# A change to a kernel

A Trainium2 kernel in raw Bass. Each change is traced through the code before it is run; then its result is given, and at the end why.

## The inputs

The reference program's inputs, by name, type and shape:

~~~text
x: float32 [3125, 128]
src: int32 [100000]
dst: int32 [100000]
edge_weight: float32 [100000]
edge_weight1: float32 [100000, 1]
L0_gnn_W1: float32 [128, 128]
L0_gnn_W2: float32 [128, 128]
L0_gnn_w_ih: float32 [384, 256]
L0_gnn_w_hh: float32 [384, 128]
L0_gnn_b_ih: float32 [384]
L0_gnn_b_hh: float32 [384]
L1_gnn_alpha_logits: float32 [4]
L2_gnn_Wq_w: float32 [128, 256]
L2_gnn_Wq_b: float32 [256]
L2_gnn_Wk_w: float32 [128, 256]
L2_gnn_Wk_b: float32 [256]
L2_gnn_Wo_w: float32 [1280, 128]
L2_gnn_Wo_b: float32 [128]
L3_gnn_msg_w1: float32 [257, 128]
L3_gnn_msg_b1: float32 [128]
L3_gnn_msg_w2: float32 [128, 128]
L3_gnn_msg_b2: float32 [128]
L3_gnn_upd_w1: float32 [256, 128]
L3_gnn_upd_b1: float32 [128]
L3_gnn_upd_w2: float32 [128, 128]
L3_gnn_upd_b2: float32 [128]
~~~

## The kernel

This version passes the check below. Parts that the changes do not touch are left out, as marked.

~~~python
import concourse.bass as bass
from concourse import mybir
from contextlib import ExitStack
F32 = mybir.dt.float32
F16 = mybir.dt.float16
BF16 = mybir.dt.bfloat16
I32 = mybir.dt.int32
ALU = mybir.AluOpType
ACT = mybir.ActivationFunctionType
AX = mybir.AxisListType
N = 3125
E = 100000
D = 128
B = 125
# ... lines 15 to 18 left out
TE = 128
CT = 7
# ... lines 21 to 29 left out
PANELS = 5
# ... lines 31 to 35 left out
CHUNKS = [(c, min(512, N - c)) for c in range(0, N, 512)]
GROUPS = [(g, min(4, NB - g)) for g in range(0, NB, 4)]
class Counter:
    def __init__(self, eng):
        self.eng = eng
# ... lines 41 to 45 left out
class Chain:
    def __init__(self, eng, sem):
        self.eng, self.sem, self.n = eng, sem, 0
    def __call__(self, ins):
        self.n += 1
        ins.then_inc(self.sem, 1)
        self.eng.wait_ge(self.sem, self.n)
class Phase:
# ... lines 54 to 59 left out
    def __exit__(self, *a):
        done = self.ctx.__exit__(*a)
# ... lines 62 to 67 left out
    def sb(self, name, shape, dt=F32):
        return self.ctx.enter_context(self.nc.sbuf_tensor(f"{self.name}_{name}", shape, dt))
    def ps(self, name="ps"):
        return self.ctx.enter_context(self.nc.psum_tensor(f"{self.name}_{name}", [128, 8, 512], F32))
    def sem(self, name):
        sem = self.nc.alloc_semaphore(f"{self.name}_{name}")
        self.sems.append(sem)
        return sem
def bc(ap, n):
    return ap.unsqueeze(2).to_broadcast([ap.shape[0], ap.shape[1], n])
SPLIT = ((0, 112), (112, B))
LANDED = 16 * len(SPLIT)
def by_parts(eng, out, in_, sem):
    for p0, p1 in SPLIT:
        eng.dma_start(out[p0:p1], in_[p0:p1]).then_inc(sem, 16)
# ... lines 83 to 88 left out
        self.eng, self.g = eng, g
# ... lines 90 to 95 left out
    def range(self, i):
        for r, val in zip(self.now, self.regs[i]):
            self.eng.reg_mov(r, val)
        return [self.eng.snap(r, min_val=0, max_val=E // TE + 1) for r in self.now]
def setup_phase(nc, g, io):
    with Phase(nc, "setup") as ph:
# ... lines 102 to 111 left out
        ones = ph.sb("ones", [128, 128])
# ... lines 113 to 118 left out
        ps = ph.ps()
        s_pad = ph.sem("pad")
        s_in = ph.sem("in")
        s_x = ph.sem("x")
        s_const = ph.sem("const")
        s_f = ph.sem("f")
        s_tr = ph.sem("tr")
        s_diag = ph.sem("diag")
        s_copied = ph.sem("copied")
        s_bc = ph.sem("bc")
        s_lim = ph.sem("lim")
        s_row = ph.sem("row")
        s_d = ph.sem("d")
        norm = Norm(ph, g.x, g.h)
        block = ph.ctx.enter_context(nc.Block())
        @block.scalar
        def _(a):
            norm.scalar(a)
        full = E // TE
        rows, tail = full - 128 * (CT - 1), E - full * TE
        @block.sync
        def _(sp):
            by_parts(sp, g.x, io["x"].rearrange("(b p) d -> p b d", p=B), s_x)
            sp.wait_ge(s_pad, 4)
            for r, a in zip(raw, (io["dst"], io["src"], io["w"], io["ea"])):
                sp.dma_start(r[:, 0:CT - 1, :],
                             a[0:128 * (CT - 1) * TE].rearrange("(c q p) -> q c p", q=128, p=TE)).then_inc(s_in, 16)
                sp.dma_start(r[0:rows, CT - 1, :],
                             a[128 * (CT - 1) * TE:full * TE].rearrange("(q p) -> q p", p=TE)).then_inc(s_in, 16)
                sp.dma_start(r[rows:rows + 1, CT - 1, 0:tail],
                             a[full * TE:E].rearrange("(q p) -> q p", q=1)).then_inc(s_in, 16)
        @block.gpsimd
        def _(pool):
# ... lines 152 to 154 left out
            pool.memset(g.ident[:], 0.0).then_inc(s_const, 1)
# ... lines 156 to 169 left out
            pool.memset(ones[:], 1.0).then_inc(s_const, 1)
            pool.memset(g.h[:, :, D:D + 1], 1.0).then_inc(s_const, 1)
        @block.tensor
        def _(pe):
# ... lines 174 to 176 left out
            for i, a in enumerate((dst_q, src_q, raw[2], raw[3])):
                for c in range(CT):
                    last = pe.transpose(ps[:, 2 * i + c // 4, (c % 4) * 128:(c % 4) * 128 + 128], a[:, c, :], g.ident[:])
                last.then_inc(s_tr, 1)
# ... lines 181 to 190 left out
            last.then_inc(s_row, 1)
        @block.vector
        def _(v):
            do = Chain(v, s_d)
            v.wait_ge(s_x, LANDED)
# ... lines 196 to 207 left out
            v.wait_ge(s_tr, 4)
# ... lines 209 to 247 left out
            v.wait_ge(s_row, 1)
            v.tensor_copy(g.bounds[:], ps[0:1, 4, 0:256])
class Norm:
    SQUARES = 18
    SCALED = 10
    def __init__(self, ph, x, out):
# ... lines 254 to 261 left out
        self.s_done = [ph.sem(f"norm{i}") for i in range(2)]
    def wait(self, eng):
        for sem in self.s_done:
            eng.wait_ge(sem, 1)
    def vector(self, v):
# ... lines 267 to 270 left out
        v.tensor_scalar(m[:], m[:], -1.0 / D, None, ALU.mult).then_inc(self.s_mean, 1)
# ... lines 272 to 276 left out
        v.tensor_scalar(var[:], var[:], 1.0 / D, EPS, ALU.mult, ALU.add).then_inc(self.s_v, 1)
# ... lines 278 to 295 left out
def build_phase(nc, g, dr, io, w):
    with Phase(nc, "build") as ph:
# ... lines 298 to 304 left out
        ps = ph.ps()
# ... lines 306 to 315 left out
        s_tr = ph.sem("tr")
        s_moved = [ph.sem(f"moved{i}") for i in range(2)]
        s_n1 = ph.sem("n1")
        s_n1c = ph.sem("n1c")
        s_sum = ph.sem("sum")
# ... lines 321 to 325 left out
        block = ph.ctx.enter_context(nc.Block())
        NG = len(GROUPS)
        COUNT = 3
        FINISH = 2
        EVEN, ODD = (NG + 1) // 2, NG // 2
# ... lines 331 to 340 left out
        def staging(eng, w, j, parity, d, rounds_done):
            eng.wait_ge(s_free[1], rounds_done)
            if j == 0 and d is not None:
                eng.wait_ge(s_n1, d)
                eng.wait_ge(s_sumadd, d)
# ... lines 346 to 348 left out
        def move_transposed(eng, copy, odd, d, x, after=lambda i: None):
            eng.wait_ge(s_adjout, d * LANDED + 1)
            for i in range(odd, NG, 2):
                b0, n = GROUPS[i]
                eng.wait_ge(s_tr, d * NG + (i + 1))
                copy(adj_t[:, b0 * B:(b0 + n) * B], ps[0:B, TURN[x][i], 0:n * B]).then_inc(s_moved[odd], 1)
# ... lines 355 to 369 left out
        def _(v):
# ... lines 371 to 384 left out
            def row_sums(d, parity):
# ... lines 386 to 388 left out
                v.tensor_reduce(rowsum[:], adj[parity][:], AX.X, ALU.add).then_inc(s_sum, 1)
                v.wait_ge(s_sum, d + 1)
                v.tensor_tensor(g.wsum_src[:], g.wsum_src[:], rowsum[:], ALU.add).then_inc(s_sumadd, 1)
# ... lines 392 to 416 left out
        def _(pe):
            rounds = Counter(pe)
            ahead = windows_ahead(pe)
            pe.sem_inc(s_n1, 1)
            for s in range(2):
                pe.sem_inc(s_half[s], 1)
                pe.sem_inc(s_free[s], 1)
            def products(bank, start):
                n = rounds.next()
                for s in range(2):
                    pe.wait_ge(s_ready[s], n)
                    pe.wait_ge(s_scaled[s], n)
                    for k in (0, COUNT, 1, 2):
                        col = 0
                        for off, c0, c1 in PIECES[k == COUNT]:
                            opens = start and s == 0 and ((k == 0) or (off == 2))
                            last = pe.matmul(ps[0:B, bank + off, c0:c1], left[s][:, k, 0:B],
                                             right[s][:, col:col + c1 - c0], start=opens, stop=False,
                                             skip_group_check=True)
                            col += c1 - c0
                        if k == COUNT:
                            last.then_inc(s_half[s], 1)
                    last.then_inc(s_free[s], 1)
            def finish(d, x, parity, load_next):
# ... lines 441 to 443 left out
                for i, (b0, n) in enumerate(GROUPS):
# ... lines 445 to 450 left out
                    last.then_inc(s_tr, 1)
# ... lines 452 to 481 left out
        def _(a):
            rounds = Counter(a)
            ahead = windows_ahead(a)
            a.sem_inc(s_n1c, 1)
            def scaled(t, w, j, first):
                n = rounds.next()
                for s in range(2):
# ... lines 489 to 492 left out
                    a.activation(left[s][:, 2, :], left[s][:, COUNT, :], ACT.Copy,
                                 scale=g.wpart[2][:, at]).then_inc(s_scaled[s], 1)
            def staged(w, j, parity, d, rounds_done):
# ... lines 496 to 501 left out
                for k, (off, c0, c1) in enumerate(PIECES[1]):
                    last = a.activation(flat[:, col:col + c1 - c0], ps[0:B, bank + off, c0:c1], ACT.Copy,
                                        accum_out=g.winsum[:, bass.ds(w * 2 + k, 1)])
                    col += c1 - c0
                last.then_inc(s_staged, 1)
            def finish(d, x, between):
                move_transposed(a, lambda out, in_: a.activation(out, in_, ACT.Copy), 1, d, x)
                between()
                a.wait_ge(s_n1, d + 2)
                a.activation(g.n1[:, bass.ds(d, 1), :].rearrange("p a k -> p (a k)"), ps[0:B, 7, 0:D + 1],
                             ACT.Copy).then_inc(s_n1c, 1)
            def block_of(d, parity):
                def between(w, j):
                    before_window(w, j, d, parity, staged, a.snap(rounds.reg))
                    if j == FINISH and parity is None:
# ... lines 517 to 521 left out
            with a.Fori(0, NB // 2) as pair:
# ... lines 523 to 528 left out
        def _(pool):
            def unstage(w, j):
                pool.wait_ge(s_staged, w + 1)
                pool.sem_inc(s_tick, 1)
# ... lines 533 to 536 left out
            def block_of(d, first):
                if not first:
                    pool.wait_ge(s_cntout, d * 2 * LANDED)
# ... lines 540 to 542 left out
                pool.sem_inc(s_cnt, 1)
            pool.sem_inc(s_unstaged, 1)
            block_of(0, True)
            with pool.Fori(1, NB) as d:
                block_of(d, False)
        @block.sync
        def _(sp):
            load_gate_weights(sp, io, w, s_weights)
            sp.sem_inc(s_adjout, 1)
            with sp.Fori(0, NB) as d:
                built, moved = sp.snap(d + 1), [sp.snap(d * n + n) for n in (EVEN, ODD)]
                sp.wait_ge(s_cnt, built)
                sp.sem_inc(s_tick, 1)
                for i in range(2):
                    by_parts(sp, dr.cnt[i, bass.ds(d, 1), :, :].rearrange("a p n -> p (a n)"),
                             cnt[i][:].rearrange("p h k -> p (h k)"), s_cntout)
                for sem, n in zip(s_moved, moved):
                    sp.wait_ge(sem, n)
                    sp.sem_inc(s_tick, 1)
                by_parts(sp, dr.adj_t[bass.ds(d, 1), :, :].rearrange("a p n -> p (a n)"), adj_t[:], s_adjout)
            sp.wait_ge(s_cntout, NB * 2 * LANDED)
            sp.wait_ge(s_adjout, NB * LANDED + 1)
            sp.wait_ge(s_weights, 7 * 16)
class Obj:
    pass
def program(nc, io, out):
    ctx = ExitStack()
    Phase.used.clear()
    with ctx:
        def sb(name, shape, dt=F32):
            return ctx.enter_context(nc.sbuf_tensor(name, shape, dt))
        g, dr, w = Obj(), Obj(), Obj()
        dr.cnt = nc.dram_tensor("cnt_panels", (2, NB, B, N), BF16, kind="Internal").ap()
        dr.adj_t = nc.dram_tensor("adj_rows", (NB, B, N), F32, kind="Internal").ap()
        dr.table = nc.dram_tensor("src_table", (N, D), F32, kind="Internal").ap()
        g.x = sb("x", [B, NB, D])
        g.h = sb("h", [B, NB, D + 1])
        g.ident = sb("ident", [128, 128])
# ... lines 581 to 590 left out
        with ExitStack() as gates:
# ... lines 592 to 596 left out
            w.bih = sb_gates("w_bih", [3, 3 * D])
            w.bhh = sb_gates("w_bhh", [3, 3 * D])
            w.alpha = sb_gates("w_alpha", [B, 4])
            with ExitStack() as building:
                def sb_build(name, shape, dt=F32):
                    return building.enter_context(nc.sbuf_tensor(name, shape, dt))
                g.key_id = sb_build("key_id", [128, KEVEN], F16)
                g.key = sb_build("key", [128, NT])
                g.win_base = sb_build("win_base", [128, NW])
                g.lane = sb_build("lane", [128, NT])
                g.wpart = [sb_build(f"wpart{i}", [128, NT]) for i in range(3)]
                setup_phase(nc, g, io)
                build_phase(nc, g, dr, io, w)
            gate_and_propagation(nc, g, dr, io, w)
        attention_and_messages(nc, g, dr, io, out)
def bias_rows(nc, g, io, w, ph):
    n = g.bias_rows.shape[1]
    left, part, kept = (ph.sb(name, [3, n]) for name in ("bias_left", "bias_part", "bias_kept"))
    cut = ph.sb("bias_cut", [3, n], BF16)
    s_bin = ph.sem("bin")
    s_bias = ph.sem("bias")
    def run(pool):
        for at, name in ((BIAS_QK, "Wq_b"), (BIAS_QK + HEADS * D, "Wk_b"), (BIAS_MESSAGE, "mb1")):
            k = D if name == "mb1" else HEADS * D
            pool.dma_start(left[:, at:at + k],
                           io[name].rearrange("(a k) -> a k", a=1).to_broadcast([3, k])).then_inc(s_bin, 16)
        do = Chain(pool, s_bias)
        do(pool.tensor_copy(left[:, 0:3 * D], w.brow[:]))
        do(pool.tensor_copy(left[:, 3 * D:4 * D], w.bhh[:, 2 * D:3 * D]))
        pool.wait_ge(s_bin, 48)
        for i in range(3):
            do(pool.tensor_copy(cut[:], left[:]))
            do(pool.tensor_copy(part[:], cut[:]))
            if i < 2:
                do(pool.tensor_tensor(left[:], left[:], part[:], ALU.subtract))
            do(pool.tensor_scalar(part[:], part[:], g.ident[0:3, i:i + 1], None, ALU.mult))
            do(pool.tensor_copy(kept[:], part[:]) if i == 0 else
               pool.tensor_tensor(kept[:], kept[:], part[:], ALU.add))
        do(pool.tensor_copy(g.bias_rows[:], kept[:]))
    return run
def spmm_t_phase(nc, g, dr, name, y_in, y, hops, scale=None, alpha=None, aside=None,
                 normed=False):
    R = 5
# ... lines 640 to 660 stand in the diff
        if beside:
# ... lines 662 to 679 stand in the diff
                with sp.Fori(0, STEPS) as o:
                    for i in range(R):
                        sp.wait_ge(s_used[i], sp.snap(hop * STEPS + o + 1))
# ... lines 683 to 748 stand in the diff
    for j, b in enumerate(blocks):
        last = pe.transpose(ps[:, bank, j * B:(j + 1) * B], in_(b), ident[0:B, 0:B])
    last.then_inc(sem, 1)
def load_gate_weights(sp, io, w, sem):
    for out, in_ in ((w.sides[0], io["W1"]), (w.sides[1], io["W2"]),
                     (w.ih, io["w_ih"].rearrange("(t p) k -> p t k", p=128)),
                     (w.hh, io["w_hh"].rearrange("(t p) k -> p t k", p=128)),
                     (w.bih, io["b_ih"].rearrange("(a k) -> a k", a=1).to_broadcast([3, 3 * D])),
                     (w.bhh, io["b_hh"].rearrange("(a k) -> a k", a=1).to_broadcast([3, 3 * D])),
                     (w.alpha, io["alpha"].rearrange("(a k) -> a k", a=1).to_broadcast([B, 4]))):
        sp.dma_start(out[:], in_).then_inc(sem, 16)
def weights_phase(nc, g, io, w):
    with Phase(nc, "gruw") as ph:
        wih_t = ph.sb("wih_t", [128, 2, 3 * D])
        ps = ph.ps()
        s_tr = ph.sem("tr")
        s_c = ph.sem("c")
        s_m = ph.sem("m")
        s_d = ph.sem("d")
        block = ph.ctx.enter_context(nc.Block())
        @block.tensor
        def _(pe):
            for i in range(2):
                for t in range(3):
                    last = pe.transpose(ps[:, i, t * D:(t + 1) * D], w.ih[:, t, i * D:(i + 1) * D], g.ident[:])
                last.then_inc(s_tr, 1)
            for t in range(3):
                last = pe.transpose(ps[:, 2, t * D:(t + 1) * D], w.hh[:, t, :], g.ident[:])
            last.then_inc(s_tr, 1)
            pe.wait_ge(s_c, 3)
            for i in range(2):
                last = pe.matmul(ps[:, 3 + i, 0:3 * D], w.sides[i][:], wih_t[:, i, :], start=True, stop=True)
            last.then_inc(s_m, 1)
        @block.vector
        def _(v):
            v.wait_ge(s_tr, 3)
            for i in range(2):
                v.tensor_copy(wih_t[:, i, :], ps[:, i, 0:3 * D]).then_inc(s_c, 1)
            v.tensor_copy(w.whh_t[:], ps[:, 2, 0:3 * D]).then_inc(s_c, 1)
            do = Chain(v, s_d)
            do(v.tensor_tensor(w.brow[:, 0:2 * D], w.bih[:, 0:2 * D], w.bhh[:, 0:2 * D], ALU.add))
            do(v.tensor_copy(w.brow[:, 2 * D:3 * D], w.bih[:, 2 * D:3 * D]))
            v.wait_ge(s_m, 1)
            for i in range(2):
                v.tensor_copy(w.m[:, i, :], ps[:, 3 + i, 0:3 * D])
            do(v.tensor_reduce(w.sums[:, 0:1], w.alpha[:], AX.X, ALU.max))
            v.tensor_scalar(w.alpha[:], w.alpha[:], w.sums[:, 0:1], None, ALU.subtract).then_inc(s_c, 1)
            v.wait_ge(s_c, 5)
            do(v.tensor_reduce(w.sums[:, 0:1], w.alpha[:], AX.X, ALU.add))
            do(v.reciprocal(w.sums[:, 1:2], w.sums[:, 0:1]))
            do(v.tensor_scalar(w.alpha[:], w.alpha[:], w.sums[:, 1:2], None, ALU.mult))
            for sums, out in ((g.wsum_src[:], w.r_src[:]), (g.n1[:, :, D], w.r_dst[:])):
                do(v.tensor_scalar(w.pos[:], sums, 0.0, None, ALU.is_gt))
                do(v.tensor_tensor(out, sums, w.pos[:], ALU.mult))
                do(v.tensor_scalar(w.neg[:], w.pos[:], -1.0, 1.0, ALU.mult, ALU.add))
                do(v.tensor_tensor(out, out, w.neg[:], ALU.add))
                do(v.reciprocal(out, out))
                do(v.tensor_tensor(out, out, w.pos[:], ALU.mult))
            do(v.tensor_tensor(g.n1[:, :, 0:D], g.n1[:, :, 0:D], bc(w.r_dst[:], D), ALU.mult))
        @block.scalar
        def _(a):
            a.wait_ge(s_c, 4)
            a.activation(w.alpha[:], w.alpha[:], ACT.Exp).then_inc(s_c, 1)
def gru_phase(nc, g, w, n2):
    with Phase(nc, "gru") as ph:
        tr = [ph.sb(f"tr{i}", [D, N]) for i in range(3)]
        rz = ph.sb("rz", [B, NB, 2 * D])
        t = ph.sb("t", [B, NB, D])
        ones = ph.sb("ones", [3, B], BF16)
        ps = ph.ps()
        s_one = ph.sem("one")
        s_tr = ph.sem("tr")
# ... lines 821 to 826 left out
        block = ph.ctx.enter_context(nc.Block())
        jobs = [(i, b0, n) for i in range(3) for b0, n in GROUPS]
# ... lines 829 to 831 left out
        def _(pe):
            for k, (i, b0, n) in enumerate(jobs):
                if k >= 8:
                    pe.wait_ge(s_c[k % 2], (k - 8) // 2 + 1)
                transposed(pe, ps, k % 8, lambda b: srcs[i][:, b, 0:D], g.ident, range(b0, b0 + n), s_tr)
            pe.wait_ge(s_c[0], even)
            pe.wait_ge(s_c[1], odd)
            pe.wait_ge(s_one, 1)
            for b in range(NB):
# ... lines 841 to 844 left out
                pe.matmul(ps[0:B, p, 0:3 * D], tr[0][:, at], w.m[:, 0, :], start=True, stop=False)
                pe.matmul(ps[0:B, p, 0:3 * D], tr[1][:, at], w.m[:, 1, :], start=False, stop=False)
                pe.matmul(ps[0:B, p, 0:2 * D], tr[2][:, at], w.whh_t[:, 0:2 * D], start=False, stop=False)
                pe.matmul(ps[0:B, p, 0:3 * D], ones[:], g.bias_rows[:, 0:3 * D], start=False, stop=True)
                pe.matmul(ps[0:B, q, 0:D], tr[2][:, at], w.whh_t[:, 2 * D:3 * D], start=True, stop=False)
                pe.matmul(ps[0:B, q, 0:D], ones[:], g.bias_rows[:, 3 * D:4 * D], start=False, stop=True).then_inc(s_g, 1)
        @block.scalar
        def _(a):
            for k, (i, b0, n) in enumerate(jobs):
                if k % 2 == 0:
                    a.wait_ge(s_tr, k + 1)
                    a.activation(tr[i][:, b0 * B:(b0 + n) * B], ps[:, k % 8, 0:n * B], ACT.Copy).then_inc(s_c[0], 1)
            for b in range(NB):
                a.wait_ge(s_g, b + 1)
                a.activation(rz[:, b, :], ps[0:B, 2 * (b % 3), 0:2 * D], ACT.Sigmoid).then_inc(s_sig, 1)
            a.wait_ge(s_t, NB)
            a.activation(t[:], t[:], ACT.Tanh).then_inc(s_nn, 1)
        @block.vector
        def _(v):
            v.memset(ones[:], 1.0).then_inc(s_one, 1)
            for k, (i, b0, n) in enumerate(jobs):
                if k % 2 == 1:
                    v.wait_ge(s_tr, k + 1)
                    v.tensor_copy(tr[i][:, b0 * B:(b0 + n) * B], ps[:, k % 8, 0:n * B]).then_inc(s_c[1], 1)
            do = Chain(v, s_d)
            for b in range(NB):
                v.wait_ge(s_sig, b + 1)
                do(v.tensor_tensor(t[:, b, :], rz[:, b, 0:D], ps[0:B, 2 * (b % 3) + 1, 0:D], ALU.mult))
                v.tensor_tensor(t[:, b, :], t[:, b, :], ps[0:B, 2 * (b % 3), 2 * D:3 * D], ALU.add).then_inc(s_t, 1)
            v.wait_ge(s_nn, 1)
            do(v.tensor_tensor(rz[:, :, 0:D], g.h[:, :, 0:D], t[:], ALU.subtract))
            do(v.tensor_tensor(rz[:, :, 0:D], rz[:, :, 0:D], rz[:, :, D:2 * D], ALU.mult))
            do(v.tensor_tensor(g.x[:], g.x[:], t[:], ALU.add))
            do(v.tensor_tensor(g.x[:], g.x[:], rz[:, :, 0:D], ALU.add))
def query_key_phase(nc, g, io, a2):
    with Phase(nc, "qk") as ph:
        h_t = ph.sb("h_t", [D, N])
# ... lines 882 to 886 left out
        ones = ph.sb("ones", [B, 1])
        onerow = ph.sb("onerow", [3, B], BF16)
        ksum = ph.sb("ksum", [D, HEADS])
        ps = ph.ps()
        s_in = ph.sem("in")
        s_one = ph.sem("one")
        s_wo = ph.sem("wo")
        s_tr = ph.sem("tr")
# ... lines 895 to 906 left out
        norm = Norm(ph, g.x, g.h)
        block = ph.ctx.enter_context(nc.Block())
# ... lines 909 to 911 left out
        def _(sp):
            for i, n in enumerate(("Wq", "Wk")):
                sp.dma_start(wqk[:, i, :], io[n + "_w"]).then_inc(s_in, 16)
            sp.dma_start(a2.wo[:], io["Wo_w"].rearrange("(t p) k -> p t k", p=D)).then_inc(s_wo, 16)
            sp.dma_start(a2.wob[:], io["Wo_b"].rearrange("(a k) -> a k", a=1).to_broadcast([B, D])).then_inc(s_wo, 16)
            sp.wait_ge(s_wo, 32)
        @block.tensor
        def _(pe):
            norm.wait(pe)
# ... lines 921 to 925 left out
            pe.wait_ge(s_one, 2)
# ... lines 927 to 956 left out
        def _(a):
            norm.scalar(a)
            for k, (b0, n) in enumerate(GROUPS):
                if k % 2 == 0:
                    a.wait_ge(s_tr, k + 1)
                    a.activation(h_t[:, b0 * B:(b0 + n) * B], ps[:, k, 0:n * B], ACT.Copy).then_inc(s_c[0], 1)
# ... lines 963 to 974 left out
            for k, (h, b0, n) in enumerate(jobs):
                if k % 2 == 0:
                    a.wait_ge(s_qt, k + 1)
                    a.activation(a2.qs_t[:, h, b0 * B:(b0 + n) * B], ps[:, k % 4, 0:n * B], ACT.Copy).then_inc(s_qtc[0], 1)
        @block.vector
        def _(v):
            do = Chain(v, s_d)
            v.memset(ones[:], 1.0).then_inc(s_one, 1)
            v.memset(onerow[:], 1.0).then_inc(s_one, 1)
            norm.vector(v)
            norm.wait(v)
            for k, (b0, n) in enumerate(GROUPS):
                if k % 2 == 1:
                    v.wait_ge(s_tr, k + 1)
# ... lines 989 to 996 left out
            for i, t, b0, b1 in ((1, a2.ks, 0, NB), (0, q, 0, HALF), (0, q, HALF, NB)):
                heads = t[:, b0:b1, :].rearrange("p b (h k) -> p (b h) k", h=HEADS)
                v.tensor_tensor(heads, heads, bc(inv[:, i, b0:b1, :].rearrange("p b h -> p (b h)"), D),
                                ALU.mult).then_inc(s_unit, 1)
# ... lines 1001 to 1012 left out
def term_phase(nc, g, dr, a2, k, last_term, panels):
    with Phase(nc, f"term{k}") as ph:
        R = 2
# ... lines 1016 to 1018 left out
        NG = len(GROUPS)
# ... lines 1020 to 1027 left out
        ps = ph.ps()
        s_most = ph.sem("most")
        s_flag = ph.sem("flag")
        s_tr = ph.sem("tr")
        s_tc = ph.sem("tc")
        s_y = ph.sem("y")
        s_yc = ph.sem("yc")
        s_kv = ph.sem("kv")
        s_part = [ph.sem(f"part{p}") for p in range(3)]
        s_rest = [ph.sem(f"rest{p}") for p in range(2)]
        s_vs = ph.sem("vs")
        s_row = ph.sem("row")
        s_d = ph.sem("d")
        block = ph.ctx.enter_context(nc.Block())
# ... lines 1042 to 1045 left out
            def _(sp):
                for i in range(EARLY):
                    by_parts(sp, panels.buf[i][:], dr.cnt[0, i, :, :], panels.s_in[i])
        @block.tensor
        def _(pe):
            def project(i, b0, n):
                pe.wait_ge(s_tc, 2 * i + 2)
# ... lines 1053 to 1059 left out
                last.then_inc(s_y, 1)
            if k == 0:
                pe.transpose(ps[0:1, 7, W:W + B], a2.most[:], g.ident[0:B, 0:B]).then_inc(s_most, 1)
# ... lines 1063 to 1069 left out
            if not last_term:
# ... lines 1071 to 1078 left out
                last.then_inc(s_row, 1)
        @block.scalar
        def _(a):
            for i in range(NG):
                b0, n = GROUPS[i]
                for h in range(HEADS):
                    a.wait_ge(s_tr, 2 * i + h + 1)
                    if i >= 2:
                        a.wait_ge(s_y, i - 1)
                    a.activation(t_t[:, 2 * (i % 2) + h, 0:n * B], ps[:, 2 * (i % 2) + h, 0:n * B],
                                 ACT.Copy, accum_out=by_group[:, h, i:i + 1]).then_inc(s_tc, 1)
                if i < CUTS:
                    a.activation(a2.xp[:, cut(i), 0, 0:W], a2.t[:, cut(i), 0:W], ACT.Copy).then_inc(s_part[0], 1)
                for p in (1, 2):
                    if 0 <= i - p < CUTS:
                        a.wait_ge(s_rest[p - 1], i - p + 1)
                        a.activation(a2.xp[:, cut(i - p), p, 0:W], rest[(i - p) % R][:], ACT.Copy).then_inc(s_part[p], 1)
        @block.gpsimd
        def _(pool):
            if k == 0:
                pool.memset(a2.xp[:, :, 0, W:W + 1], 1.0)
        @block.vector
        def _(v):
            do = Chain(v, s_d)
            def add_projection(i):
                b0, n = GROUPS[i]
                v.wait_ge(s_y, i + 1)
# ... lines 1106 to 1108 left out
                else:
                    v.tensor_tensor(a2.y[:, b0:b0 + n, :], a2.y[:, b0:b0 + n, :], blocks, ALU.add).then_inc(s_yc, 1)
            for i in range(NG + 1):
                if i < CUTS:
                    v.wait_ge(s_part[0], i + 1)
                    if i >= R:
                        v.wait_ge(s_part[2], i - R + 1)
# ... lines 1116 to 1130 left out
            if not last_term:
                v.wait_ge(s_tc, HEADS * NG)
# ... lines 1133 to 1138 left out
                v.sem_inc(s_vs, 1)
                v.wait_ge(s_kv, 1)
                v.tensor_copy(a2.kv[:], ps[:, 6, 0:W])
                v.wait_ge(s_row, 1)
                do(v.tensor_copy(a2.vsum[:], ps[0:3, 7, 0:W]))
            else:
                v.wait_ge(s_yc, NG)
                do(v.tensor_tensor(a2.y[:], a2.y[:], a2.wob[:].unsqueeze(1).to_broadcast([B, NB, D]), ALU.add))
                do(v.scalar_tensor_tensor(g.x[:], a2.y[:], 1.0 / HEADS, g.x[:], ALU.mult, ALU.add))
def count_phase(nc, g, dr, a2, k, panels):
    R = PANELS
    STEPS = NB // R
    W = HEADS * D
    lo = D if k == 0 else 0
    with Phase(nc, f"count{k}") as ph:
        panel = panels.buf + [ph.sb(f"panel{i}", [B, N], BF16) for i in range(EARLY, R)]
        s_in = panels.s_in
        ps = ph.ps()
        s_zero = ph.sem("zero")
        s_used = [ph.sem(f"used{i}") for i in range(R)]
        s_added = [ph.sem(f"added{i}") for i in range(R)]
        s_tick = ph.sem("tick")
        block = ph.ctx.enter_context(nc.Block())
        @block.gpsimd
        def _(pool):
            pool.memset(a2.t[:], 0.0).then_inc(s_zero, 1)
        @block.sync
        def _(sp):
            nparts = sp.value_load(a2.nparts[0:1, 0:1], min_val=1, max_val=2)
            for i in range(EARLY, R):
                by_parts(sp, panel[i][:], dr.cnt[0, i, :, :], s_in[i])
            rows = dr.cnt.rearrange("q a p n -> (q a) p n")
            with sp.Fori(1, nparts * STEPS) as step:
                for i in range(R):
                    sp.wait_ge(s_used[i], step)
                    sp.sem_inc(s_tick, 1)
                    by_parts(sp, panel[i][:], rows[bass.ds(step * R + i, 1), :, :]
                             .rearrange("a p n -> p (a n)"), s_in[i])
        @block.tensor
        def _(pe):
            nparts = pe.value_load(a2.nparts[0:1, 0:1], min_val=1, max_val=2)
            rounds = Counter(pe)
            for i in range(R):
                pe.sem_inc(s_added[i], 1)
            with pe.Fori(0, nparts):
                with pe.Fori(0, STEPS):
                    n = rounds.next()
                    landed = pe.snap(n * LANDED)
                    for i in range(R):
# ... lines 1188 to 1195 left out
                        last.then_inc(s_used[i], 1)
        @block.vector
        def _(v):
            nparts = v.value_load(a2.nparts[0:1, 0:1], min_val=1, max_val=2)
            rounds = Counter(v)
            v.wait_ge(s_zero, 1)
            with v.Fori(0, nparts):
                with v.Fori(0, STEPS) as o:
                    n = rounds.next()
                    used = n
                    for i in range(R):
                        at = a2.t[:, bass.ds(o * R + i, 1), lo:W + 1].rearrange("p a k -> p (a k)")
                        v.wait_ge(s_used[i], used)
                        v.tensor_tensor(at, at, ps[0:B, i, lo:W + 1], ALU.add).then_inc(s_added[i], 1)
def combine_phase(nc, g, a2, k):
    W = HEADS * D
    with Phase(nc, f"comb{k}") as ph:
# ... lines 1213 to 1215 left out
        ps = ph.ps()
        s_one = ph.sem("one")
# ... lines 1218 to 1220 left out
        block = ph.ctx.enter_context(nc.Block())
        K = 8
        @block.tensor
        def _(pe):
            pe.wait_ge(s_one, 1)
            for b in range(NB):
                if b >= K:
                    pe.wait_ge(s_free, b - K + 1)
                pe.matmul(ps[0:B, b % K, 0:W], onerow[:], a2.vsum[:], start=True, stop=False, skip_group_check=True)
                for h in range(HEADS):
                    at = slice(h * D, (h + 1) * D)
                    last = pe.matmul(ps[0:B, b % K, at], a2.qs_t[:, h, b * B:(b + 1) * B], a2.kv[:, at], start=False,
                                     stop=True, skip_group_check=True)
                last.then_inc(s_at, 1)
        @block.vector
        def _(v):
            do = Chain(v, s_d)
            v.memset(onerow[:], 1.0).then_inc(s_one, 1)
# ... lines 1239 to 1256 left out
def message_table_phase(nc, g, dr, io, a3):
    with Phase(nc, "table") as ph:
# ... lines 1259 to 1261 left out
        ps = ph.ps()
        s_in = ph.sem("in")
        s_one = ph.sem("one")
        s_tr = ph.sem("tr")
# ... lines 1266 to 1269 left out
        norm = Norm(ph, g.x, g.h)
        block = ph.ctx.enter_context(nc.Block())
        @block.sync
        def _(sp):
            sp.dma_start(w1[:], io["mw1"][0:2 * D, :].rearrange("(a p) k -> p a k", p=D)).then_inc(s_in, 16)
            sp.dma_start(a3.q_all[B:B + 1, :, :],
                         io["mw1"][2 * D:2 * D + 1, :].unsqueeze(1).to_broadcast([1, NB, D])).then_inc(s_in, 16)
            sp.wait_ge(s_pc[0], NB)
            by_parts(sp, dr.table.rearrange("(b p) d -> p b d", p=B), src[:], s_out)
            sp.wait_ge(s_out, LANDED)
            sp.wait_ge(s_in, 32)
        @block.tensor
        def _(pe):
            norm.wait(pe)
# ... lines 1284 to 1288 left out
            pe.wait_ge(s_one, 1)
            for b in range(NB):
# ... lines 1291 to 1295 left out
                pe.matmul(ps[0:B, b % 8, D:2 * D], onerow[:], g.bias_rows[:, BIAS_MESSAGE:BIAS_MESSAGE + D],
                          start=False, stop=True,
                          skip_group_check=True).then_inc(s_p, 1)
        @block.scalar
        def _(a):
            norm.scalar(a)
            for k, (b0, n) in enumerate(GROUPS):
                if k % 2 == 0:
                    a.wait_ge(s_tr, k + 1)
                    a.activation(a3.h_t[:, b0 * B:(b0 + n) * B], ps[:, k, 0:n * B], ACT.Copy).then_inc(s_c[0], 1)
            for b in range(NB):
                a.wait_ge(s_p, b + 1)
                a.activation(src[:, b, :], ps[0:B, b % 8, 0:D], ACT.Copy).then_inc(s_pc[0], 1)
        @block.vector
        def _(v):
            v.memset(onerow[:], 1.0).then_inc(s_one, 1)
            norm.vector(v)
            for k, (b0, n) in enumerate(GROUPS):
                if k % 2 == 1:
                    v.wait_ge(s_tr, k + 1)
                    v.tensor_copy(a3.h_t[:, b0 * B:(b0 + n) * B], ps[:, k, 0:n * B]).then_inc(s_c[1], 1)
            for b in range(NB):
                v.wait_ge(s_pc[0], b + 1)
                v.tensor_copy(a3.q_all[0:B, b, :], ps[0:B, b % 8, D:2 * D]).then_inc(s_pc[1], 1)
def edge_phase(nc, g, dr, a3):
    S = 5
    with Phase(nc, "edge") as ph:
        idx = [ph.sb(f"idx{s}", [128, 1], I32) for s in range(S)]
        rows = [ph.sb(f"rows{s}", [128, D]) for s in range(S)]
# ... lines 1325 to 1328 left out
        ps = ph.ps()
        s_lane = ph.sem("lane")
        s_idx = [ph.sem(f"idx{s}") for s in range(S)]
        s_rows = [ph.sem(f"rows{s}") for s in range(S)]
        s_hot = [ph.sem(f"hot{s}") for s in range(S)]
        s_tr = [ph.sem(f"tr{s}") for s in range(S)]
# ... lines 1335 to 1337 left out
        s_sum = [ph.sem(f"sum{s}") for s in range(S)]
        s_out = ph.sem("out")
        s_tick = ph.sem("tick")
        block = ph.ctx.enter_context(nc.Block())
# ... lines 1342 to 1349 left out
        def _(pool):
            pool.iota(lane_id[:], [[1, B]], base=0, channel_multiplier=0,
                      allow_small_or_imprecise_dtypes=True).then_inc(s_lane, 1)
            rounds = Counter(pool)
            ranges = Ranges(pool, g, 1)
            ranges.load(0, 128)
            def gather(t, first):
                n = rounds.next()
                for s in range(S):
                    pool.wait_ge(s_idx[s], n)
                    pool.sem_inc(s_tick, 1)
                    pool.indirect_dma_start(rows[s][:], None, dr.table,
                                            bass.IndirectOffsetOnAxis(ap=idx[s][:], axis=0)).then_inc(s_rows[s], 16)
            with pool.Fori(0, NB) as d:
                tiles(pool, ranges, d, gather)
        @block.vector
        def _(v):
# ... lines 1367 to 1370 left out
            with v.Fori(0, NB) as d:
                def one_hot(t, first):
                    n = rounds.next()
                    def index(s):
                        v.wait_ge(s_pre[s], n)
                        v.tensor_copy(idx[s][:], g.src_idx[:, bass.ds(t + s, 1)]).then_inc(s_idx[s], 1)
                    index(0)
                    index(1)
                    for s in range(S):
                        at = bass.ds(t + s, 1)
                        v.wait_ge(s_sum[s], n)
# ... lines 1382 to 1388 left out
        def _(pe):
# ... lines 1390 to 1393 left out
            for s in range(S):
                pe.sem_inc(s_sum[s], 1)
                pe.sem_inc(s_pre[s], 1)
            with pe.Fori(0, NB) as d:
                def turned(s, n):
                    pe.wait_ge(s_hot[s], n)
                    pe.transpose(ps[0:B + 1, s, 0:128], hot[s][:], g.ident[:]).then_inc(s_tr[s], 1)
                def before_relu(s, n, landed):
# ... lines 1402 to 1405 left out
                    pe.matmul(ps[:, s, 128:256], g.ident[:], rows[s][:], start=False, stop=True).then_inc(s_pre[s], 1)
                def summed(s, n, start=False, stop=False):
                    pe.wait_ge(s_act[s], n)
                    pe.matmul(ps[:, SUMS, 0:B], act[s][:], hot[s][:, 0:B], start=start, stop=stop,
                              skip_group_check=True).then_inc(s_sum[s], 1)
# ... lines 1411 to 1430 left out
        def _(a):
# ... lines 1432 to 1434 left out
            a.sem_inc(s_out, 1)
            def sums_of(d, n):
                a.wait_ge(s_sum[S - 1], n)
                a.activation(a3.agg_t[:, bass.ds(d * B, B)], ps[:, SUMS, 0:B], ACT.Copy).then_inc(s_out, 1)
            def block_of(d, before):
                def steps(t, first):
                    n = rounds.next()
                    def turned(s):
                        a.wait_ge(s_tr[s], n)
                        a.activation(hot_t[s][:], ps[0:B + 1, s, 0:128], ACT.Copy).then_inc(s_hot_t[s], 1)
# ... lines 1445 to 1459 left out
def update_phase(nc, g, io, a3, out):
    with Phase(nc, "upd") as ph:
# ... lines 1462 to 1472 left out
        ps = ph.ps()
        s_in = ph.sem("in")
        s_t = ph.sem("t")
        s_tc = ph.sem("tc")
# ... lines 1477 to 1483 left out
        s_x = ph.sem("x")
        s_out = ph.sem("out")
        block = ph.ctx.enter_context(nc.Block())
        @block.sync
        def _(sp):
            sp.dma_start(mw2[:], io["mw2"]).then_inc(s_in, 16)
            sp.dma_start(mb2[:], io["mb2"].rearrange("(k a) -> k a", a=1)).then_inc(s_in, 16)
            sp.dma_start(uw1[:], io["uw1"].rearrange("(a p) k -> p a k", p=D)).then_inc(s_in, 16)
            sp.dma_start(ub1[:], io["ub1"].rearrange("(k a) -> k a", a=1)).then_inc(s_in, 16)
            sp.dma_start(uw2[:], io["uw2"]).then_inc(s_in, 16)
            sp.dma_start(ub2[:], io["ub2"].rearrange("(a k) -> a k", a=1).to_broadcast([B, D])).then_inc(s_in, 16)
            sp.wait_ge(s_x, 1)
            by_parts(sp, out.rearrange("(b p) d -> p b d", p=B), g.x[:], s_out)
            sp.wait_ge(s_out, LANDED)
        @block.tensor
        def _(pe):
            pe.wait_ge(s_in, 96)
            pe.transpose(ps[:, 6, 0:D], mw2[:], g.ident[:]).then_inc(s_t, 1)
            pe.wait_ge(s_tc, 1)
# ... lines 1503 to 1523 left out
        def _(a):
            a.wait_ge(s_in, 96)
            for k, (b0, n) in enumerate(GROUPS):
                a.wait_ge(s_u, k + 1)
                if k >= 2:
                    a.wait_ge(s_o, k - 1)
                a.activation(u[k % 2][:, 0:n * B], ps[:, k % 2, 0:n * B], ACT.Relu, bias=ub1[:]).then_inc(s_uc, 1)
        @block.vector
        def _(v):
            v.wait_ge(s_t, 1)
            v.tensor_copy(mw2_t[:], ps[:, 6, 0:D]).then_inc(s_tc, 1)
# ... lines 1535 to 1538 left out
            v.tensor_tensor(g.x[:], g.x[:], g.h[:, :, 0:D], ALU.add).then_inc(s_tc, 1)
# ... lines 1540 to 1560 left out
def gate_and_propagation(nc, g, dr, io, w):
    with ExitStack() as ctx:
        def sb(name, shape, dt=F32):
            return ctx.enter_context(nc.sbuf_tensor(name, shape, dt))
# ... lines 1565 to 1567 left out
        w.sums = sb("w_sums", [B, 2])
# ... lines 1569 to 1577 left out
def attention_and_messages(nc, g, dr, io, out):
    with ExitStack() as ctx:
        def sb(name, shape, dt=F32):
            return ctx.enter_context(nc.sbuf_tensor(name, shape, dt))
# ... lines 1582 to 1603 left out
    with ExitStack() as ctx:
        def sb(name, shape, dt=F32):
            return ctx.enter_context(nc.sbuf_tensor(name, shape, dt))
# ... lines 1607 to 1635 left out
~~~

## The check

Each version is built for the chip and then run in the instruction-level simulator with its race detector on. The run must end, and the outputs must be finite and agree with the reference within bounds. A version can fail by a data race, a semaphore race, a deadlock, NaN or inf, wrong values, a read of memory that it has not written, or a refusal by the build. The simulator fills memory that was never written with NaN and refuses most reads of bytes that still belong to an earlier tile.

## Change 1, to the kernel above

~~~diff
--- before.py
+++ after.py
@@ -640,21 +640,15 @@
     STEPS = NB // R
     with Phase(nc, name) as ph:
         rows = [ph.sb(f"rows{i}", [B, N]) for i in range(R)]
-        y_one = [ph.sb(f"y_one{i}", [B, D]) for i in range(R)]
-        y_t = ph.sb("y_t", [D, N])
         ps = ph.ps()
         s_row = [ph.sem(f"row{i}") for i in range(R)]
         s_used = [ph.sem(f"used{i}") for i in range(R)]
-        s_one = [ph.sem(f"one{i}") for i in range(R)]
         s_tick = ph.sem("tick")
         s_sum = ph.sem("sum")
-        s_tc = [ph.sem(f"tc{i}") for i in range(2)]
-        s_tr = ph.sem("tr")
         s_y = [ph.sem(f"y{i}") for i in range(2)]
         s_x = ph.sem("x")
         NG = len(GROUPS)
-        CHUNKS_OF = [(len(CHUNKS) + 1 - i) // 2 for i in range(2)]
-        GROUPS_OF = [(NG + 1 - i) // 2 for i in range(2)]
+        OF = [(NG + 1) // 2, NG // 2]
         beside = aside(ph) if aside else None
         norm = Norm(ph, g.x, y_in) if normed else None
         block = ph.ctx.enter_context(nc.Block())
@@ -662,18 +656,8 @@
             @block.gpsimd
             def _(pool):
                 beside(pool)
-        def moved_back(eng, copy, hop, part):
-            eng.wait_ge(s_sum, hop + 1)
-            for k in range(part, len(CHUNKS), 2):
-                c, n = CHUNKS[k]
-                copy(y_t[:, c:c + n], ps[:, k, 0:n]).then_inc(s_tc[part], 1)
-            for k in range(part, NG, 2):
-                b0, n = GROUPS[k]
-                eng.wait_ge(s_tr, hop * NG + (k + 1))
-                if alpha is not None and k < 2:
-                    eng.wait_ge(s_x, hop + 1)
-                copy(y[:, b0:b0 + n, 0:D],
-                     ps[0:B, k, 0:n * D].rearrange("p (a k) -> p a k", k=D)).then_inc(s_y[part], 1)
+        def sums(b0, n):
+            return ps[0:B, b0 // 4, 0:n * D].rearrange("p (a k) -> p a k", k=D)
         @block.sync
         def _(sp):
             with sp.Fori(0, hops) as hop:
@@ -683,66 +667,68 @@
                         sp.sem_inc(s_tick, 1)
                         by_parts(sp, rows[i][:], dr.adj_t[bass.ds(o * R + i, 1), :, :]
                                  .rearrange("a p n -> p (a n)"), s_row[i])
+        @block.tensor
+        def _(pe):
+            if norm:
+                norm.wait(pe)
+            for i in range(R):
+                pe.sem_inc(s_used[i], 1)
+            def products(hop, o, first, last):
+                for i in range(R):
+                    pe.wait_ge(s_row[i], (hop * STEPS + o + 1) * LANDED)
+                    opens, closes = first and i == 0, last and i == R - 1
+                    for k, (b0, n) in enumerate(GROUPS):
+                        if opens and alpha is not None:
+                            pe.wait_ge(s_y[k % 2], hop * OF[k % 2] + (k // 2 + 1))
+                        for j in range(n):
+                            done = pe.matmul(ps[0:B, k, j * D:(j + 1) * D], rows[i][:, (b0 + j) * B:(b0 + j + 1) * B],
+                                             y_in[:, bass.ds(o * R + i, 1), 0:D].rearrange("p a k -> p (a k)"),
+                                             start=opens and j == 0, stop=closes and j == n - 1,
+                                             skip_group_check=True)
+                        if closes:
+                            done.then_inc(s_sum, 1)
+                    if not closes:
+                        done.then_inc(s_used[i], 1)
+                if last:
+                    pe.drain().then_inc(s_used[R - 1], 1)
+            if alpha is not None:
+                for part in range(2):
+                    pe.sem_inc(s_y[part], OF[part])
+            with pe.Fori(0, hops) as hop:
+                products(hop, 0, True, False)
+                with pe.Fori(1, STEPS - 1) as o:
+                    products(hop, o, False, False)
+                products(hop, STEPS - 1, False, True)
+        def moved(eng, copy, hop, part):
+            if hop is not None:
+                eng.wait_ge(s_x, hop + 1)
+            for k in range(part, NG, 2):
+                b0, n = GROUPS[k]
+                eng.wait_ge(s_sum, k + 1 if hop is None else eng.snap(hop * NG + (k + 1)))
+                copy(y[:, b0:b0 + n, 0:D], b0, n).then_inc(s_y[part], 1)
         @block.scalar
         def _(a):
-            def ones(hop, o):
-                for i in range(R):
-                    a.wait_ge(s_used[i], a.snap(hop * STEPS + o + 1))
-                    a.activation(y_one[i][:], y_in[:, bass.ds(o * R + i, 1), 0:D].rearrange("p a k -> p (a k)"),
-                                 ACT.Copy).then_inc(s_one[i], 1)
-            def hop_of(hop):
-                with a.Fori(0, STEPS) as o:
-                    ones(hop, o)
-                moved_back(a, lambda out, in_: a.activation(out, in_, ACT.Copy), hop, 0)
             if norm:
                 norm.scalar(a)
-                norm.wait(a)
-            hop_of(0)
-            if hops > 1:
-                with a.Fori(1, hops) as hop:
-                    for part in range(2):
-                        a.wait_ge(s_y[part], hop * GROUPS_OF[part])
-                    hop_of(hop)
-        @block.tensor
-        def _(pe):
-            for i in range(R):
-                pe.sem_inc(s_used[i], 1)
-            def products(hop, o, first):
-                for i in range(R):
-                    pe.wait_ge(s_row[i], (hop * STEPS + o + 1) * LANDED)
-                    pe.wait_ge(s_one[i], hop * STEPS + o + 1)
-                    for k, (c, n) in enumerate(CHUNKS):
-                        last = pe.matmul(ps[:, k, 0:n], y_one[i][:], rows[i][:, c:c + n], start=first and i == 0,
-                                         stop=False, skip_group_check=True)
-                    last.then_inc(s_used[i], 1)
-            with pe.Fori(0, hops) as hop:
-                products(hop, 0, True)
-                with pe.Fori(1, STEPS) as o:
-                    products(hop, o, False)
-                pe.drain().then_inc(s_sum, 1)
-                for part in range(2):
-                    pe.wait_ge(s_tc[part], (hop + 1) * CHUNKS_OF[part])
-                for k, (b0, n) in enumerate(GROUPS):
-                    for j in range(n):
-                        last = pe.transpose(ps[0:B, k, j * D:(j + 1) * D], y_t[:, (b0 + j) * B:(b0 + j + 1) * B], g.ident[:])
-                    last.then_inc(s_tr, 1)
-                for part in range(2):
-                    pe.wait_ge(s_y[part], (hop + 1) * GROUPS_OF[part])
+            if alpha is not None:
+                with a.Fori(0, hops) as hop:
+                    moved(a, lambda out, b0, n: a.activation(out, sums(b0, n), ACT.Copy), hop, 0)
         @block.vector
         def _(v):
             if norm:
                 norm.vector(v)
                 norm.wait(v)
-            if alpha is not None:
-                v.scalar_tensor_tensor(g.x[:], y_in[:, :, 0:D], alpha[:, 0:1], g.x[:], ALU.mult, ALU.add).then_inc(s_x, 1)
-            with v.Fori(0, hops) as hop:
-                moved_back(v, v.tensor_copy, hop, 1)
+            if alpha is None:
                 for part in range(2):
-                    v.wait_ge(s_y[part], (hop + 1) * GROUPS_OF[part])
-                if scale is not None:
-                    v.tensor_tensor(y[:, :, 0:D], y[:, :, 0:D], bc(scale, D), ALU.mult)
-                if alpha is not None:
-                    v.wait_ge(s_x, hop + 1)
+                    moved(v, lambda out, b0, n: v.tensor_tensor(out, sums(b0, n), bc(scale[:, b0:b0 + n], D), ALU.mult),
+                          None, part)
+            else:
+                v.scalar_tensor_tensor(g.x[:], y_in[:, :, 0:D], alpha[:, 0:1], g.x[:], ALU.mult,
+                                       ALU.add).then_inc(s_x, 1)
+                with v.Fori(0, hops) as hop:
+                    moved(v, lambda out, b0, n: v.tensor_copy(out, sums(b0, n)), hop, 1)
+                    for part in range(2):
+                        v.wait_ge(s_y[part], (hop + 1) * OF[part])
                     v.scalar_tensor_tensor(g.x[:], y[:, :, 0:D], alpha[:, bass.ds(hop + 1, 1)], g.x[:], ALU.mult,
                                            ALU.add).then_inc(s_x, 1)
 def transposed(pe, ps, bank, in_, ident, blocks, sem):
~~~

### Trace

1. The hunks in order.
 - Allocations: `y_one`, `y_t`, `s_one`, `s_tc` and `s_tr` go. `OF = [(NG + 1) // 2, NG // 2]` replaces `CHUNKS_OF` and `GROUPS_OF`.
 - `moved_back` goes. `sums(b0, n)` views bank `b0 // 4`, partitions 0 to B.
 - SP is unchanged: it loads `rows[i]`, waits on `s_used[i]` and increments `s_row[i]`.
 - PE: the adjacency rows become stationary and `y_in` becomes moving. Seven banks are touched, with `s_sum` per bank, `s_used`, and a pre-increment of `s_y`.
 - `moved` evacuates banks into `y`, with waits on `s_x` and `s_sum` and an increment of `s_y[part]`.
 - ACT takes even banks when `alpha` is given. DVE takes odd banks, or all banks with the scale folded in when `alpha` is None.
 - The DVE accumulation into `g.x` keeps its waits on `s_y`, now `(hop + 1) * OF[part]`.

2. Shapes and arithmetic. With N = 3125 and B = 125, NB = 25, so `GROUPS` is (0,4), (4,4), ..., (20,4), (24,1). NG = 7, OF = [4, 3], STEPS = 5. A matmul has stationary `rows[i][:, (b0 + j) * B:...]` at [125, 125] and moving `y_in[:, block, 0:D]` at [125, 128]. The output is [125, 128] in `ps[0:B, k, j*128:...]`. Four outputs fill 512 fp32, exactly one bank. The old path formed the transpose of the same sum and then transposed it back, so the maths agrees.

3. Does one start per bank lose a partial sum? In hop 0, o = 0, i = 0, bank 0: j = 0 has `start=opens and j == 0` true, which clears the bank's bits. j = 1, 2, 3 find clear bits on disjoint columns and overwrite. Later i and o accumulate. The Trainium skill's PSUM page allows exactly this: start only on the first matmul in the bank, with disjoint columns for the rest. Bank 6 has one block. The values stand.

4. Row buffers. `s_used[i]` starts at 1. For i = 0..3, `done.then_inc(s_used[i], 1)` adds 5 per hop. For i = 4, steps o = 0..3 add 4, and `pe.drain().then_inc(s_used[R - 1], 1)` adds the fifth. SP waits for `hop * STEPS + o + 1`: 1 at the first load, 2 at o = 1, 6 at the start of hop 1. Matmuls complete in program order, so the last `done` covers the earlier readers. `s_row[i]` reaches 32 per load, and the next load of that slot is issued only after PE used the last one. Nothing overlaps there.

5. Sums ready. `done.then_inc(s_sum, 1)` sits on the last block of each bank in the closing product, 7 per hop. The evacuator of bank k waits for `hop * NG + (k + 1)`: 1 for bank 0, 7 for bank 6 in hop 0, 14 in hop 1. PE is working on other banks at that time, so no bank is shared.

6. Can an evacuation overwrite `y` while PE still reads it as `y_in`, if a caller passes one tensor for both? The closing product is o = 4, i = 4, reading block 24 only. Banks 0..5 write blocks 0..23. Bank 6 writes block 24 and waits for all seven increments. These touch different bytes or come afterwards.

7. Reopening banks. PE does `pe.sem_inc(s_y[part], OF[part])`, so `s_y` starts at [4, 3]. In hop 0 the waits are 1, 1, 2, 2, 3, 3, 4 for k = 0..6, all met. In hop 1, bank 0 waits for 4 + 1 = 5, which is the initial 4 plus ACT's first evacuation. Bank 6 waits for 8 and bank 5 for 3 + 3 = 6. The offset is right for PE. Block 0 of `y_in` is in group 0, written before the count 5, and all groups are written before i = 1. This consumer is served.

8. Does the other consumer of `s_y` know of that offset? DVE runs, per hop, `moved(v, ..., hop, 1)`, then `v.wait_ge(s_y[part], (hop + 1) * OF[part])`, then `v.scalar_tensor_tensor(g.x[:], y[:, :, 0:D], ...)`. In hop 0 the waits are `s_y[0] >= 4` and `s_y[1] >= 3`. PE's pre-increment alone gives 4 and 3. After the evacuations of hop 0 the values would be 8 and 6. So the waits pass before any evacuation of this hop is known to be done.

9. Is there another ordering between ACT's writes of `y` and that read? DVE's last wait in `moved` is for k = 5, `s_sum >= 6`. ACT's bank 6 write waits for `s_sum >= 7`, a later event. ACT's banks 0, 2 and 4 are triggered by 1, 3 and 5, but DVE does not wait for their completion. `s_x` runs from DVE to ACT and orders earlier reads before ACT's writes, not ACT's writes before this read. Nothing else links them. The DVE read of all 25 blocks meets ACT's writes of blocks 0..3, 8..11, 16..19 and 24 unordered.

10. DVE also reads its own `tensor_copy` outputs just written. `s_y[1] >= 3` is already met by PE's 3, so no wait separates the copy of group 5 from the read. The Vector page says a same-engine read after write without a semaphore can see stale data.

11. A middle hop, hop 1: the waits are 8 and 6, the values at the end of hop 0's evacuations. These are one hop behind again, so every hop has the gap. Stale sums would also give wrong `g.x`, but the unordered pair comes first.

12. The `alpha is None` branch. `scale[:, b0:b0 + n]` broadcasts to [B, n, D]. One input is PSUM and the other SBUF, legal for VectorE, with fp32 output to SBUF. The waits are k + 1 for k = 0, 2, 4, 6, 1, 3, 5, which is valid because the counter only grows. PE takes no `s_y` wait. `norm.wait(pe)` covers `y_in` when `normed`. The callers' arguments are left out, so whether `scale` is always given there is not printed. Nothing visible fails in this branch.

13. Semaphore order. PE's pre-increments precede its matmuls, which precede `s_sum`, which precedes ACT and DVE increments. So the increments on each `s_y` are ordered, and the fault is a threshold one hop short rather than an ambiguous wait. No wait is too high, so no hang follows from it.

14. Forecast: the propagation phase with `alpha` should be reported as a data race between ACT's or DVE's evacuation writes of `y` and DVE's accumulating read. The certain piece is ACT's group 6 (block 24), which no wait covers. Wrong values rank behind it, since the race detector meets the pair first.

Verdict before the run: it fails with a data race (chance of passing: 4 in 100).

### Result

The version failed with a data race.

~~~text
RaceCondition: Single-core race (core 0)
READ(y) without proper synchronization with prior op WRITE(y) which is Activation instruction #2508, but this READ is only synchronized with Activation instructions through #2507.
Prior Instruction I-7174 : ACT Activation wait:S[hops_sum]>=R[Activation_tmp_7171] out=[dt.float32@y_set:[[3200, 125], [1, 512]]] in=[dt.float32@hops_ps_set:[[4096, 125], [1, 512]], 0, 1, 0] func=ActivationFunctionType.Copy  update:S[hops_y0]++1
Current Instruction I-7252 : DVE TensorScalarPtr out=[dt.float32@x_set:[[3200, 125], [1, 3200]]] in=[dt.float32@y_set:[[3200, 125], [1, 3200]], dt.float32@w_alpha_set:R[DVE_tmp_7253][[4, 125], [1, 1]], dt.float32@x_set:[[3200, 125], [1, 3200]]] op0=AluOpType.mult reverse0=False op1=AluOpType.add reverse1=False apply_transpose=False is_tensor_scalar_addr=False is_scalar_tensor_tensor=True is_tensor_tensor_scan=False negate_second_output=False  update:S[hops_x]++1
~~~

## Trying a fix

Step 8 found the fault. The unfinished write I-7174 increments `hops_y0`, which is `s_y[0]`, and I-7252 is the accumulating read. The write covers 512 elements, so it is a four-block group, not block 24. DVE's threshold must also count PE's `OF[part]`.

~~~diff
--- before.py
+++ after.py
@@ -729,5 +729,5 @@
                     moved(v, lambda out, b0, n: v.tensor_copy(out, sums(b0, n)), hop, 1)
                     for part in range(2):
-                        v.wait_ge(s_y[part], (hop + 1) * OF[part])
+                        v.wait_ge(s_y[part], (hop + 2) * OF[part])
                     v.scalar_tensor_tensor(g.x[:], y[:, :, 0:D], alpha[:, bass.ds(hop + 1, 1)], g.x[:], ALU.mult,
                                            ALU.add).then_inc(s_x, 1)
~~~

In hop 0 DVE now waits for 8 and 6, reached only after the four ACT and three DVE evacuations; each later hop adds 4 and 3. The next hop's increments follow `s_x`, so they cannot be mistaken for counted ones, and no threshold exceeds what arrives. DVE's own copies are covered too. No memory is added. The remaining risk is a second fault hidden by the first, in left-out callers or in the ordering of bank reuse. Chance of passing: 91 in 100.

The patched version passed the check.

The run confirms that the higher threshold removes the reported race and that no second fault showed behind it; the patched version was not run on a chip. The patch cures the fault by one changed line. It gives up only the overlap of DVE's accumulating read with the same hop's evacuations, which was the fault itself. PE's waits on `s_y` already count the credit, so no other printed wait needs mending.

## Why change 1 failed

The rule comes from the code's counts: a wait for at least a count proves only what its threshold counts, so a starting credit belongs in the threshold of every engine that needs the work behind it. Before the change `s_y` started at zero and `(hop + 1) * GROUPS_OF[part]` was exact.

A chip could be harmed too. The engines run independently, and the VectorE page of the Trainium skill reports stale reads in a same-engine read after write without a semaphore. `g.x` could take old or partial sums (not run).

The trace in hindsight. The forecast of the trace was right. Step 8 decided it, and step 9 showed that no other wait orders ACT's writes before the read. Step 14 says "The certain piece is ACT's group 6 (block 24)"; the reported write is of a four-block group, and step 9 had already left groups 0, 2 and 4 uncovered. The same-engine gap of step 10 was not reported, and the patched version's higher wait closes it as well. Step 12 rested on callers that are left out; the patched version's pass shows no fault there.

To carry over. When a semaphore gets a starting credit so that a first wait passes, recompute the threshold of every engine that waits on it; here the producer-side wait counted the credit and the reader's wait did not.
